# A change to a kernel

A Trainium2 kernel in Tile for eight cores. Each change is traced through the code before it is run; then its result is given, and at the end why.

## The inputs

From the reference program:

~~~python
kernel_name = 'mk_xattn_ffn_d1_seqx_r4_45e52d'
~~~

The reference program's inputs, by name, type and shape, before any split over the cores:

~~~text
x: bfloat16 [16, 112, 1024]
ctx_4096: bfloat16 [16, 375, 1024]
L0_xattn_wq: bfloat16 [1024, 1024]
L0_xattn_wk: bfloat16 [256, 1024]
L0_xattn_wv: bfloat16 [256, 1024]
L0_xattn_wo: bfloat16 [1024, 1024]
L0_xattn_ln_w: bfloat16 [1024]
L0_ffn_weight: bfloat16 [1024, 1024]
L0_ffn_bias: bfloat16 [1024]
L0_ffn_gate_w: bfloat16 [8, 1024]
L0_ffn_in_channel_scale: bfloat16 [8, 1024]
L0_ffn_out_channel_scale: bfloat16 [8, 1024]
~~~

## The kernel

This version passes the check below.

~~~python
import concourse.bass as bass
import concourse.tile as tile
from concourse import mybir
from concourse.libnrt import PhysicalAddress, get_dma_mask_from_physical, logical_to_physical_core_id
from concourse.masks import make_identity
BF = mybir.dt.bfloat16
F32 = mybir.dt.float32
ACT = mybir.ActivationFunctionType
ALU = mybir.AluOpType
AX = mybir.AxisListType
R8 = ("core_a", "core_b", "hbm")
def input_shard_spec():
    return {
        "x": (R8, None, None),
        "ctx_4096": (R8, None, None),
    }
def kernel(tc, ins, outs):
    nc = tc.nc
    out = outs[0]
    NB, Q, S, D = 2, 112, 375, 1024
    KT, ST = 8, 3
    SK = 125
    SCALE = 1.0 / (32.0 ** 0.5)
    x_d, c_d = ins["x"], ins["ctx_4096"]
    from contextlib import ExitStack
    with ExitStack() as es:
        sb = es.enter_context(tc.sbuf_pool(name="sb", bufs=1))
        wk = es.enter_context(tc.sbuf_pool(name="wk", bufs=2))
        rb_p = es.enter_context(tc.sbuf_pool(name="rb", bufs=1))
        pa = es.enter_context(tc.psum_pool(name="pa", bufs=2))
        ps = es.enter_context(tc.psum_pool(name="ps", bufs=3))
        es.enter_context(tc.manual_schedule(engines={mybir.EngineType.PE, mybir.EngineType.Activation, mybir.EngineType.DVE, mybir.EngineType.SP}))
        cflat = c_d.rearrange("b s d -> (b s) d")
        SP = 384
        COFF = [0, NB * S - SP]
        CSH = [0, S - (NB * S - SP)]
        cT = [sb.tile([128, KT, SP], BF, name=f"cT{b}") for b in range(NB)]
        wkT = sb.tile([128, KT, 256], BF, name="wkT")
        wvT = sb.tile([128, KT, 256], BF, name="wvT")
        wqN_t = rb_p.tile([128, 2, KT, 512], BF, tag="A", name="wqN")
        wqT_t = rb_p.tile([128, 2, KT, 512], BF, tag="B", name="wqT")
        woT = [sb.tile([128, KT, 512], BF, name=f"woT{h}") for h in range(2)]
        wfT = [sb.tile([128, KT, 512], BF, name=f"wfT{h}") for h in range(2)]
        x_sb = sb.tile([Q, NB, D], BF, name="x_sb")
        lnr = sb.tile([KT, 128], BF, name="lnr")
        gw = sb.tile([8, D], BF, name="gw")
        ics = sb.tile([8, D], BF, name="ics")
        ocs = sb.tile([8, D], BF, name="ocs")
        bias = sb.tile([Q, D], BF, name="bias")
        def ldT(eng, dst, src):
            eng.dma_start_transpose(out=dst, in_=src)
        wq_d, wk_d = ins["L0_xattn_wq"], ins["L0_xattn_wk"]
        ldT(nc.sync, wkT[:, 0:4, :], wk_d[:, 0:512])
        ldT(nc.sync, cT[0][:, 0:4, :], cflat[COFF[0]:COFF[0] + SP, 0:512])
        for b in range(NB):
            nc.sync.dma_start(out=x_sb[:, b, :], in_=x_d[b])
        ldT(nc.sync, wkT[:, 4:8, :], wk_d[:, 512:1024])
        ldT(nc.sync, cT[0][:, 4:8, :], cflat[COFF[0]:COFF[0] + SP, 512:1024])
        ldT(nc.sync, wvT[:], ins["L0_xattn_wv"][:, :])
        for h in range(2):
            for c in range(2):
                ldT(nc.sync, wqN_t[:, h, c * 4:c * 4 + 4, :], wq_d[h * 512:h * 512 + 512, c * 512:c * 512 + 512])
        ldT(nc.sync, cT[1][:], cflat[COFF[1]:COFF[1] + SP, :])
        for h in range(2):
            ldT(nc.sync, wfT[h][:], ins["L0_ffn_weight"][h * 512:(h + 1) * 512, :])
        for h in range(2):
            ldT(nc.sync, woT[h][:], ins["L0_xattn_wo"][h * 512:(h + 1) * 512, :])
        pid = nc.sync.partition_id()
        junk = sb.tile([128, 512], BF, name="junk")
        nc.vector.memset(junk[:], 0.0)
        ones = sb.tile([128, 32], BF, name="ones")
        nc.vector.memset(ones[:], 1.0)
        ident = sb.tile([128, 128], BF, name="ident")
        make_identity(nc, ident[:])
        nc.gpsimd.dma_start(out=lnr[:], in_=ins["L0_xattn_ln_w"].rearrange("(k p) -> k p", p=128))
        for late in (gw, ics, ocs, bias):
            nc.gpsimd.tensor_copy(late[0:1, 0:1], wqN_t[0:1, 1, 3, 0:1])
        nc.gpsimd.dma_start(out=gw[:], in_=ins["L0_ffn_gate_w"][:, :])
        nc.gpsimd.dma_start(out=ics[:], in_=ins["L0_ffn_in_channel_scale"][:, :])
        nc.gpsimd.dma_start(out=ocs[:], in_=ins["L0_ffn_out_channel_scale"][:, :])
        nc.gpsimd.dma_start(out=bias[:], in_=ins["L0_ffn_bias"][:].unsqueeze(0).to_broadcast([Q, D]))
        nc.scalar.preload_act_table_set("natural_log_exp_and_others")
        def warm(n, cols=512):
            pw = ps.tile([128, 512], F32, tag="sc", name="pw")
            for _ in range(n):
                nc.tensor.matmul(pw[:, :cols], lhsT=junk[:, 0:128], rhs=junk[:, :cols], start=True, stop=True)
        kT = sb.tile([128, 2, NB, S], BF, name="kT")
        v_sb = sb.tile([SK, NB * ST, 256], BF, name="v_sb")
        xnT = sb.tile([128, KT, NB, Q], BF, name="xnT")
        qT = sb.tile([128, 2, NB, 4, Q], BF, name="qT")
        attnT = sb.tile([128, NB, 8, Q], BF, name="attnT")
        gwT = sb.tile([128, KT, 8], BF, name="gwT")
        lnwf = sb.tile([128, KT], F32, name="lnwf")
        xfk = sb.tile([Q, NB, D], BF, name="xfk")
        x1k = sb.tile([Q, NB, D], F32, name="x1k")
        x1_a = sb.tile([Q, NB, D], F32, name="x1_a")
        st_a = sb.tile([Q, NB, 4, 6], F32, name="st_a")
        xfT_a = sb.tile([128, NB, KT, Q], BF, name="xfT_a")
        rb_a = sb.tile([Q, NB, 8], BF, name="rb_a")
        sm_a = sb.tile([Q, NB], F32, name="sm_a")
        mine = [sb.tile([Q, w], BF, name=f"mine{n}") for n, w in enumerate([256] * 8)]
        def kmm(pk, b, gh, ks):
            for k in ks:
                nc.tensor.matmul(pk[:], lhsT=wkT[:, k, gh * 128:(gh + 1) * 128], rhs=cT[b][:, k, CSH[b]:CSH[b] + S],
                                 start=(k == 0), stop=(k == KT - 1))
        def kproj(b, gh):
            pk = pa.tile([128, S], F32, tag="pa")
            kmm(pk, b, gh, range(KT))
            nc.vector.tensor_copy(kT[:, gh, b, :], pk[:])
        def vmm(b, t):
            c0 = CSH[b] + t * SK
            pv_ = pa.tile([SK, 256], F32, tag="pa")
            for k in range(KT):
                nc.tensor.matmul(pv_[:], lhsT=cT[b][:, k, c0:c0 + SK], rhs=wvT[:, k, :],
                                 start=(k == 0), stop=(k == KT - 1))
            return pv_
        def vproj(b, t, eng=None):
            pv_ = vmm(b, t)
            if eng == "a":
                nc.scalar.copy(v_sb[:, b * ST + t, :], pv_[:])
            else:
                nc.vector.tensor_copy(v_sb[:, b * ST + t, :], pv_[:])
        def mean_rstd(srcs, mul, eps):
            st = wk.tile([Q, 2, 6], F32, tag="st")
            for h in range(2):
                nc.vector.bn_stats(st[:, h, :], srcs[h])
            mv = wk.tile([Q, 2], F32, tag="mv")
            nc.vector.bn_aggr(mv[:], st[:].rearrange("p a b -> p (a b)"))
            rs = wk.tile([Q, 1], F32, tag="rs")
            nc.vector.tensor_scalar(rs[:], mv[:, 1:2], mul, eps, ALU.mult, ALU.add)
            nc.scalar.activation(rs[:], rs[:], ACT.Ln)
            nc.scalar.activation(rs[:], rs[:], ACT.Exp, scale=-0.5)
            return mv, rs
        def xstats():
            mv = wk.tile([Q, NB, 2], F32, tag="mvx")
            for b in range(NB):
                st_ = wk.tile([Q, 2, 6], F32, tag="st")
                for h in range(2):
                    nc.vector.bn_stats(st_[:, h, :], x_sb[:, b, h * 512:(h + 1) * 512])
                nc.vector.bn_aggr(mv[:, b, :], st_[:].rearrange("p a b -> p (a b)"))
            rs = wk.tile([Q, NB], F32, tag="rsx")
            nc.vector.tensor_scalar(rs[:], mv[:, :, 1], 1.0 + 1e-5, 1e-10, ALU.mult, ALU.add)
            nc.scalar.activation(rs[:], rs[:], ACT.Ln)
            nc.scalar.activation(rs[:], rs[:], ACT.Exp, scale=-0.5)
            return mv, rs
        def xnorm(b, mv, rs):
            xn = wk.tile([Q, D], BF, tag="xn")
            nc.vector.tensor_scalar(xn[:], x_sb[:, b, :], mv[:, b, 0:1], rs[:, b:b + 1], ALU.subtract, ALU.mult)
            return xn
        def xtr(b, xn):
            pt = ps.tile([128, KT, 128], BF, tag="sc", name="ptx")
            for k in range(KT):
                nc.tensor.transpose(pt[:, k, :Q], xn[:, k * 128:(k + 1) * 128], ident[:Q, :Q])
            nc.vector.tensor_copy(xnT[:, :, b, :], pt[:, :, :Q])
        def permute(gh, k, eng):
            o = wqT_t[:, gh, k, :].rearrange("p (r g d) -> p g r d", r=4, g=4)
            i = wqN_t[:, gh, k, :].rearrange("p (g r d) -> p g r d", r=4, g=4)
            if eng == "a":
                nc.scalar.activation(o, i, ACT.Copy, scale=lnwf[:, k:k + 1])
            else:
                nc.vector.tensor_scalar(o, i, lnwf[:, k:k + 1], None, ALU.mult)
        def qmm(dst, gh, r, ks):
            for k in ks:
                nc.tensor.matmul(dst, lhsT=wqT_t[:, gh, k, r * 128:r * 128 + 128], rhs=xnT[:, k],
                                 start=(k == 0), stop=(k == KT - 1))
        def qproj1(gh, r):
            pq = pa.tile([128, NB, Q], F32, tag="pa")
            qmm(pq[:], gh, r, range(KT))
            nc.vector.tensor_copy(qT[:, gh, :, r, :], pq[:])
        eTs = {}
        def score(b, gh, t):
            if (b, gh) not in eTs:
                eTs[b, gh] = wk.tile([SK, ST, 4, 4, Q], BF, tag="eT", name=f"eT{b}{gh}")
            eT = eTs[b, gh]
            scs = [ps.tile([SK, 2, 512], F32, tag="sc", name="sc") for _ in range(2)]
            for g in range(4):
                pr = slice(g * 32, g * 32 + 32)
                nc.tensor.matmul(scs[g // 2][:, g % 2, :4 * Q], lhsT=kT[pr, gh, b, t * SK:(t + 1) * SK],
                                 rhs=qT[pr, gh, b].rearrange("p r q -> p (r q)"), start=True, stop=True)
            for g2 in range(2):
                nc.scalar.activation(eT[:, t, g2 * 2:g2 * 2 + 2].rearrange("p g r q -> p g (r q)"),
                                     scs[g2][:, :, :4 * Q], ACT.Exp, scale=SCALE)
        def pv(b, gh, g2, late=False):
            eT = eTs[b, gh]
            if late:
                po = ps.tile([128, 2, 2 * Q], F32, tag="sc", name="po")
            else:
                po = pa.tile([128, 2, 2 * Q], F32, tag="pa", name="po")
            for t in range(ST):
                for r in range(4):
                    pr = slice(r * 32, r * 32 + 32)
                    nc.tensor.matmul(po[pr, 1, :], lhsT=ones[:SK, :], rhs=eT[:, t, 2 * g2:2 * g2 + 2, r, :],
                                     start=(t == 0), stop=(t == ST - 1), tile_position=(0, r * 32))
            for g in (2 * g2, 2 * g2 + 1):
                for t in range(ST):
                    for r in range(4):
                        pr = slice(r * 32, r * 32 + 32)
                        vc = (gh * 4 + g) * 32
                        nc.tensor.matmul(po[pr, 0, (g % 2) * Q:(g % 2 + 1) * Q], lhsT=v_sb[:, b * ST + t, vc:vc + 32], rhs=eT[:, t, g, r, :],
                                         start=(t == 0), stop=(t == ST - 1), tile_position=(0, r * 32))
            pos[b, gh, g2] = po
        pos = {}
        fbs = {}
        chk = sb.tile([128, 16], F32, name="chk")
        nc.gpsimd.memset(chk[:], 0.0)
        lden = sb.tile([128, 8, 2 * Q], F32, name="lden")
        rrs = sb.tile([128, 8, 2 * Q], F32, name="rrs")
        flag = sb.tile([1, 1], mybir.dt.int32, name="flag")
        all_chk = sb.tile([128, 8, 16], F32, name="all_chk")
        good = sb.tile([128, 1], BF, name="good")
        def guard_send():
            with tc.collective(replica_groups=[list(range(8))], shared_outs=[all_chk[:]], sems=1, stream="flag") as cc:
                inc = cc.remote_dma_broadcast_einops(all_chk[:], chk[:], remote_sem=cc.sems[0], repeat="R p f -> S p R f")
                cc.wait_inc(cc.sems[0], inc, acquire=[all_chk[:]])
        def any_flag():
            mx = wk.tile([128, 1], F32, tag="mx", name="mx")
            nc.vector.tensor_reduce(mx[:], all_chk[:].rearrange("p r f -> p (r f)"), AX.X, ALU.max)
            nc.vector.tensor_scalar(good[:], mx[:], 34.5, None, ALU.is_lt)
            pc = ps.tile([1, 1], F32, tag="sc", name="pc")
            nc.tensor.matmul(pc[:], lhsT=ones[:, 0:1], rhs=good[:], start=True, stop=True)
            nc.vector.tensor_scalar(flag[:], pc[:], 128 - 0.5, None, ALU.is_lt)
            return nc.values_load(flag[0:1, 0:1], min_val=0, max_val=1)
        def exact_attention(b):
            an = fbs["an"].rearrange("q (a g r d) -> q a g r d", a=2, g=4, r=4)
            kv = v_sb[:].rearrange("p (b t) (h g c) -> p b t h g c", b=NB, h=2, g=4)
            gm = fbs["gm"]
            bs = bass.ds(b, 1)
            with tc.For_i(0, 2, 1) as gh:
                hs = bass.ds(gh, 1)
                ks = fbs["ks"]
                nc.vector.tensor_copy(ks[:, :S], kT[:, hs, bs, :].rearrange("p a b s -> p (a b s)"))
                with tc.For_i(0, 4, 1) as r:
                    rs = bass.ds(r, 1)
                    qs = fbs["qs"]
                    nc.vector.tensor_copy(qs[:], qT[:, hs, bs, rs, :].rearrange("p a b c q -> p (a b c q)"))
                    with tc.For_i(0, 4, 1) as g:
                        gs = bass.ds(g, 1)
                        qm = fbs["qm"]
                        nc.vector.tensor_tensor(qm[:], qs[:], gm[:, gs].to_broadcast([128, Q]), ALU.mult)
                        sc = ps.tile([Q, 512], F32, tag="sc", name="sc")
                        nc.tensor.matmul(sc[:, :S], lhsT=qm[:], rhs=ks[:, :S], start=True, stop=True)
                        nm = wk.tile([Q, 1], F32, tag="nm", name="nm")
                        nc.vector.tensor_reduce(nm[:], sc[:, :S], AX.X, ALU.max)
                        nc.vector.tensor_scalar(nm[:], nm[:], -SCALE, None, ALU.mult)
                        p = fbs["p"]
                        sm = wk.tile([Q, 1], F32, tag="sm", name="sm")
                        nc.scalar.activation(p[:, :S], sc[:, :S], ACT.Exp, bias=nm[:], scale=SCALE, accum_out=sm[:])
                        nc.vector.reciprocal(sm[:], sm[:])
                        nc.vector.tensor_scalar(p[:, :S], p[:, :S], sm[:], None, ALU.mult)
                        pt = ps.tile([SK, ST, 128], BF, tag="sc", name="pt")
                        for t in range(ST):
                            nc.tensor.transpose(pt[:, t, :Q], p[:, t * SK:(t + 1) * SK], ident[:Q, :Q])
                        pT = fbs["pT"].rearrange("s (t q) -> s t q", t=ST)
                        nc.vector.tensor_copy(pT[:], pt[:, :, :Q])
                        po = ps.tile([Q, 32], F32, tag="sc", name="po")
                        for t in range(ST):
                            nc.tensor.matmul(po[:], lhsT=pT[:, t, :], rhs=kv[:, bs, t, hs, gs, :].rearrange("p a b c d -> p (a b c d)"),
                                             start=(t == 0), stop=(t == ST - 1))
                        nc.vector.tensor_copy(an[:, hs, gs, rs, :].rearrange("p a b c d -> p (a b c d)"), po[:])
            pt = ps.tile([128, KT, 128], BF, tag="sc", name="pt")
            af = fbs["an"]
            for k in range(KT):
                nc.tensor.transpose(pt[:, k, :Q], af[:, k * 128:(k + 1) * 128], ident[:Q, :Q])
            nc.vector.tensor_copy(attnT[:, bs, :, :].rearrange("p a k q -> p (a k) q"), pt[:, :, :Q])
        def exact_redo():
            fa = wk.tile([128, ST * 16 * Q], BF, tag="eT", name="fa")
            fb = wk.tile([128, ST * 8 * Q], F32, tag="eT", name="fb")
            o = 0
            for nme, n, w in (("an", Q, D), ("ks", 128, S + 1), ("qs", 128, Q), ("qm", 128, Q), ("p", Q, S + 1), ("pT", SK, ST * Q)):
                fbs[nme] = fa[0:n, o:o + w]
                o += w
            fbs["gm"] = fb[:, D:D + 4]
            nc.vector.tensor_reduce(fbs["gm"], ident[:].rearrange("p (g c) -> p g c", g=4), AX.X, ALU.add)
            with tc.For_i(0, NB, 1) as b:
                exact_attention(b)
            for b in range(NB):
                x1 = new_x1(b)
                for h in range(2):
                    pp = new_pp()
                    omm(pp, b, h * 512, range(KT))
                    oadd(pp, x1, b, h * 512)
                    ln_st(b, x1, h * 512)
                ln_rs(b)
                ln_act(b)
                for h in range(2):
                    ln_xf(b, x1, h)
                ln_x1b(b, x1)
                for h in range(2):
                    ffn_tr(b, h)
                for h in range(2):
                    ffn_xc(b, h)
                ffn_gate(b)
                ffn_sm(b)
                ffn_sum(b)
                ffn_rt(b)
                ffn_scale(b)
                for n in range(len(PIECES)):
                    if PIECES[n][0] == b:
                        ffn_mm(n)
                        ffn_fin(n)
            gather("redo")
            fbs.clear()
        def pvn_act(b, gh, g2, part=None):
            po = pos[b, gh, g2]
            n = (b * 2 + gh) * 2 + g2
            rr = rrs[:, n, :]
            if part != 1:
                nc.scalar.activation(lden[:, n, :], po[:, 1, :], ACT.Ln)
            if part == 0:
                return
            nc.scalar.activation(rr, lden[:, n, :], ACT.Exp, scale=-1.0)
            g0 = gh * 4 + g2 * 2
            nc.vector.tensor_tensor(attnT[:, b, g0:g0 + 2, :].rearrange("p g q -> p (g q)"), po[:, 0, :], rr, ALU.mult)
        def guard_max(h):
            nc.vector.tensor_reduce(chk[:, h:h + 1], lden[:, h * 4:h * 4 + 4, :].rearrange("p n q -> p (n q)"), AX.X, ALU.max, apply_absolute_value=True)
        def sign_act(h, k, n):
            nc.scalar.activation(wfT[h][:, k:k + n, :], wfT[h][:, k:k + n, :], ACT.Sign)
        def sign_cmp(eng, h, k, n):
            w = wfT[h][:, k:k + n, :]
            ng = wk.tile([128, n, 512], BF, tag="ng" + eng, name="ng")
            e = nc.vector if eng == "v" else nc.gpsimd
            e.tensor_scalar(ng[:], w, 0.0, None, ALU.is_lt)
            e.tensor_scalar(w, w, 0.0, None, ALU.is_gt)
            e.tensor_tensor(w, w, ng[:], ALU.subtract)
        def gates():
            pt = pa.tile([128, KT, 8], BF, tag="pa", name="pt")
            for k in range(KT):
                nc.tensor.transpose(pt[:, k, :], gw[:, k * 128:(k + 1) * 128], ident[:8, :8])
            nc.vector.tensor_copy(gwT[:], pt[:])
        def omm(pp, b, c0, ts, w=512):
            for t in ts:
                nc.tensor.matmul(pp, lhsT=attnT[:, b, t, :], rhs=woT[c0 // 512][:, t, c0 % 512:c0 % 512 + w],
                                 start=(t == 0), stop=(t == KT - 1))
        def oadd(pp, x1, b, c0, w=512):
            cs = slice(c0, c0 + w)
            nc.vector.tensor_tensor(x1[:, cs], pp, x_sb[:, b, cs], ALU.add)
        def new_x1(b):
            return x1_a[:, b]
        def new_pp():
            if fbs:
                return ps.tile([Q, 512], F32, tag="sc", name="pp")[:]
            return pa.tile([Q, 512], F32, tag="pa", name="pp")[:]
        st = [dict() for _ in range(NB)]
        def ln_st(b, x1, c0, w=512):
            nc.vector.bn_stats(st_a[:, b, c0 // w, :], x1[:, c0:c0 + w])
        def ln_rs(b, n=2):
            d = st[b]
            d["mv"] = wk.tile([Q, 2], F32, tag="mv", name="mv")
            nc.vector.bn_aggr(d["mv"][:], st_a[:, b, 0:n, :].rearrange("p a b -> p (a b)"))
            d["rs"] = wk.tile([Q, 1], F32, tag="rs", name="rs")
            nc.vector.tensor_scalar(d["rs"][:], d["mv"][:, 1:2], 1.0, 1e-5, ALU.mult, ALU.add)
        def ln_act(b):
            d = st[b]
            nc.scalar.activation(d["rs"][:], d["rs"][:], ACT.Ln)
            nc.scalar.activation(d["rs"][:], d["rs"][:], ACT.Exp, scale=-0.5)
        def ln_xf(b, x1, h):
            d = st[b]
            d["xf"] = xfk[:, b, :]
            d["x1b"] = x1k[:, b, :]
            d["xfT"], d["rb"], d["sm"] = xfT_a[:, b], rb_a[:, b], sm_a[:, b:b + 1]
            hs = slice(h * 512, h * 512 + 512)
            nc.vector.tensor_scalar(d["xf"][:, hs], x1[:, hs], d["mv"][:, 0:1], d["rs"][:], ALU.subtract, ALU.mult)
        def ln_x1b(b, x1, h=None):
            if h is None:
                nc.gpsimd.tensor_tensor(x1k[:, b, :], x1, bias[:], ALU.add)
            else:
                hs = slice(h * 512, h * 512 + 512)
                nc.vector.tensor_tensor(x1k[:, b, hs], x1[:, hs], bias[:, hs], ALU.add)
        def ffn_tr(b, h):
            d = st[b]
            d["pt", h] = ps.tile([128, 4, 128], BF, tag="sc", name="pt")
            for k in range(h * 4, h * 4 + 4):
                nc.tensor.transpose(d["pt", h][:, k - h * 4, :Q], d["xf"][:, k * 128:(k + 1) * 128], ident[:Q, :Q])
        def ffn_xc(b, h, act=False):
            d = st[b]
            o, i = d["xfT"][:, h * 4:h * 4 + 4], d["pt", h][:, :, :Q]
            if act:
                nc.scalar.copy(o, i)
            else:
                nc.vector.tensor_copy(o, i)
        def ffn_gate(b):
            d = st[b]
            pl = ps.tile([Q, 8], F32, tag="sc", name="pl")
            for k in range(KT):
                nc.tensor.matmul(pl[:], lhsT=d["xfT"][:, k, :], rhs=gwT[:, k, :], start=(k == 0), stop=(k == KT - 1))
            d["pl"] = pl
        def ffn_sm(b):
            d = st[b]
            pl = d["pl"]
            nm = wk.tile([Q, 1], F32, tag="nm", name="nm")
            nc.vector.tensor_reduce(nm[:], pl[:], AX.X, ALU.max, negate=True)
            nc.scalar.activation(d["rb"], pl[:], ACT.Exp, bias=nm[:], accum_out=d["sm"])
        def ffn_sum(b):
            d = st[b]
            sm = wk.tile([Q, 1], F32, tag="si", name="si")
            nc.vector.reciprocal(sm[:], d["sm"])
            d["s2"] = wk.tile([Q, 1], F32, tag="s2", name="s2")
            nc.vector.tensor_tensor(d["s2"][:], sm[:], sm[:], ALU.mult)
        def ffn_rt(b):
            d = st[b]
            pt = ps.tile([8, Q], BF, tag="sc", name="ptr")
            nc.tensor.transpose(pt[:], d["rb"], ident[:Q, :Q])
            d["rT"] = wk.tile([8, Q], BF, tag="rT", name="rT")
            nc.vector.tensor_copy(d["rT"][:], pt[:])
        def ffn_pi(b):
            d = st[b]
            d["pi"] = ps.tile([128, 2, 512], F32, tag="sc", name="pi")
            for k in range(KT):
                nc.tensor.matmul(d["pi"][:, k // 4, k % 4 * Q:(k % 4 + 1) * Q], lhsT=ics[:, k * 128:(k + 1) * 128], rhs=d["rT"][:], start=True, stop=True)
        def ffn_gT(b):
            d = st[b]
            d["gT"] = wk.tile([128, KT, Q], BF, tag="gT", name="gT")
            for k in range(0, KT, 2):
                nc.vector.tensor_tensor(d["gT"][:, k:k + 2, :].rearrange("p k q -> p (k q)"), d["pi"][:, k // 4, k % 4 * Q:(k % 4 + 2) * Q],
                                        d["xfT"][:, k:k + 2, :].rearrange("p k q -> p (k q)"), ALU.mult)
        def ffn_pz(b):
            d = st[b]
            pz = ps.tile([Q, 2, 512], F32, tag="sc", name="pz")
            for h in range(2):
                nc.tensor.matmul(pz[:, h, :], lhsT=d["rT"][:], rhs=ocs[:, h * 512:(h + 1) * 512], start=True, stop=True)
            d["osc"] = wk.tile([Q, 2, 512], F32, tag="osc", name="osc")
            for h in range(2):
                nc.scalar.activation(d["osc"][:, h, :], pz[:, h, :], ACT.Copy, scale=d["s2"][:])
        def ffn_scale(b):
            ffn_pi(b)
            ffn_gT(b)
            ffn_pz(b)
        PIECES = [(b, c, 256) for b in range(NB) for c in range(0, D, 256)]
        def ffn_mm(n, pool=None, ks=range(KT)):
            b, c0, w = PIECES[n]
            d = st[b]
            if ks[0] == 0:
                d["py", n] = pool.tile([Q, w], F32, tag="sc", name="py") if pool else pa.tile([Q, w], F32, tag="pa", name="py")
            for k in ks:
                nc.tensor.matmul(d["py", n][:], lhsT=d["gT"][:, k, :], rhs=wfT[c0 // 512][:, k, c0 % 512:c0 % 512 + w], start=(k == 0), stop=(k == KT - 1))
        def ffn_fa(n):
            b, c0, w = PIECES[n]
            d = st[b]
            d["ym", n] = wk.tile([Q, 512], F32, tag="ym", name="ym")
            nc.vector.tensor_tensor(d["ym", n][:, :w], d["py", n][:], d["osc"][:, c0 // 512, c0 % 512:c0 % 512 + w], ALU.mult)
        def ffn_fb(n, eng=None):
            b, c0, w = PIECES[n]
            (eng or nc.vector).tensor_tensor(mine[n][:], st[b]["ym", n][:, :w], st[b]["x1b"][:, c0:c0 + w], ALU.add)
        def ffn_fin(n):
            ffn_fa(n)
            ffn_fb(n)
        ov = out.rearrange("(r b) q d -> b q r d", b=NB)
        def gather(stream=None):
            every = []
            for b in range(NB):
                ev = rb_p.tile([Q, 7 * D], BF, tag="AB"[b], name=f"every{b}")
                for pb, c0, w in PIECES:
                    if pb == b:
                        every.append(ev[:, 7 * c0:7 * (c0 + w)].rearrange("q (r c) -> q r c", r=7))
            with tc.collective(replica_groups=[list(range(8))], shared_outs=every, sems=len(PIECES), stream=stream) as cc:
                for arm in tc.SwitchCoreId([mybir.EngineType.Pool], n=128):
                    r = arm.logical % 8
                    p0 = logical_to_physical_core_id(arm.logical - r)
                    pa0 = PhysicalAddress.from_phys(p0)
                    if r == 0:
                        cc.wait_entry_barrier(synchronizes=every)
                        for n in range(len(PIECES)):
                            cc.wait_inc(cc.sems[n], 3 * 16 + 4 * 8, acquire=[every[n]])
                    else:
                        m = get_dma_mask_from_physical(arm.pa.phys, p0)
                        for n in range(len(PIECES)):
                            cc.remote_dma(every[n][:, r - 1, :], mine[n][:], remote_sem=cc.sems[n], pid=pa0.pnc, routing_id=pa0.rid, dma_engine_mask=m)
            with tc.If(pid == 0):
                def own(n):
                    b, c0, w = PIECES[n]
                    nc.sync.dma_start(out=ov[b][:, 0, c0:c0 + w], in_=mine[n][:])
                def others(n):
                    b, c0, w = PIECES[n]
                    nc.sync.dma_start(out=ov[b][:, 1:8, c0:c0 + w], in_=every[n])
                for n in range(len(PIECES)):
                    own(n)
                    others(n)
        warm(8)
        pks = [pa.tile([128, S], F32, tag="pa", name=f"pk{gh}") for gh in range(2)]
        for gh in range(2):
            kmm(pks[gh], 0, gh, range(0, 4))
        pt = ps.tile([128, KT], BF, tag="sc", name="ptl")
        nc.tensor.transpose(pt[:], lnr[:], ident[:KT, :KT])
        nc.vector.tensor_copy(lnwf[:], pt[:])
        warm(10)
        mvx, rsx = xstats()
        for gh in range(2):
            kmm(pks[gh], 0, gh, range(4, 8))
            nc.scalar.copy(kT[:, gh, 0, :], pks[gh][:])
        xn0 = xnorm(0, mvx, rsx)
        xn1 = xnorm(1, mvx, rsx)
        xtr(0, xn0)
        xtr(1, xn1)
        vproj(0, 0, "a")
        for k in range(4):
            permute(0, k, "v")
        pqs = [ps.tile([128, 2, 512], F32, tag="sc", name=f"pq{i}") for i in range(2)]
        for k in range(4):
            for r in range(4):
                qmm(pqs[r // 2][:, r % 2, :NB * Q], 0, r, [k])
        for k in range(4, KT):
            permute(0, k, "vvav"[k - 4])
        for k in range(4, 6):
            for r in range(4):
                qmm(pqs[r // 2][:, r % 2, :NB * Q], 0, r, [k])
        for r in range(4):
            for k in range(6, KT):
                qmm(pqs[r // 2][:, r % 2, :NB * Q], 0, r, [k])
        pv1 = vmm(0, 1)
        for i in range(2):
            o = qT[:, 0, :, 2 * i:2 * i + 2, :].rearrange("p b r q -> p r b q")
            i_ = pqs[i][:, :, :NB * Q].rearrange("p r (b q) -> p r b q", b=NB)
            if i == 0:
                nc.vector.tensor_copy(o, i_)
            else:
                nc.scalar.copy(o, i_)
        nc.vector.tensor_copy(v_sb[:, 1, :], pv1[:])
        x1s = [None, None]
        L = lambda f, *a: (lambda: f(*a))
        def perm1():
            for k in range(KT):
                permute(1, k, "v")
        def sg(eng, *ix):
            def f():
                for i in ix:
                    if eng == "h":
                        sign_cmp("v", i // 8, i % 8, 1)
                    elif eng == "a":
                        sign_act(i // 4, (i % 4) * 2, 2)
                    else:
                        sign_cmp(eng, i // 4, (i % 4) * 2, 2)
            return f
        pk10 = [None]
        def kp_a():
            pk10[0] = pa.tile([128, S], F32, tag="pa", name="pk10")
            kmm(pk10[0], 1, 0, range(0, 3))
        def kp_b():
            kmm(pk10[0], 1, 0, range(3, 8))
            nc.vector.tensor_copy(kT[:, 0, 1, :], pk10[0][:])
        def kp1():
            pk10[0] = pa.tile([128, S], F32, tag="pa", name="pk11")
            kmm(pk10[0], 1, 1, range(KT))
        def kp1e():
            nc.vector.tensor_copy(kT[:, 1, 1, :], pk10[0][:])
        pp0 = [None, None]
        def o0a():
            x1s[0] = new_x1(0)
            pp0[0] = new_pp()
            omm(pp0[0], 0, 0, range(0, 4))
        def o0b():
            omm(pp0[0], 0, 0, range(4, 8))
            oadd(pp0[0], x1s[0], 0, 0)
            ln_st(0, x1s[0], 0)
        def o0c():
            pp0[1] = new_pp()
            omm(pp0[1], 0, 512, range(0, 4))
        def o0d():
            omm(pp0[1], 0, 512, range(4, 8))
            oadd(pp0[1], x1s[0], 0, 512)
            ln_st(0, x1s[0], 512)
            ln_rs(0)
            ln_x1b(0, x1s[0])
        fills = {
            0: [perm1, L(vproj, 0, 2)], 1: [L(qproj1, 1, 0), L(qproj1, 1, 1)], 2: [L(qproj1, 1, 2), L(qproj1, 1, 3), kp_a],
            3: [kp_b],
            4: [sg("v", 0), L(pv, 0, 0, 0), L(vproj, 1, 0), L(pvn_act, 0, 0, 0), sg("g", 5, 6)],
            5: [L(pv, 0, 0, 1), kp1, sg("v", 1), L(pvn_act, 0, 0, 1), kp1e],
            6: [L(vproj, 1, 1), L(pv, 0, 1, 0), sg("v", 2), L(pvn_act, 0, 1, 0)],
            7: [L(vproj, 1, 2), L(pv, 0, 1, 1), sg("h", 6), L(pvn_act, 0, 1, 1)],
            8: [sg("h", 7), o0a, gates],
            9: [L(guard_max, 0), o0b], 10: [o0c], 11: [o0d, L(pv, 1, 0, 0), L(pv, 1, 0, 1)],
        }
        for n in range(12):
            score(n // 6, (n // 3) % 2, n % 3)
            for f in fills.get(n, []):
                f()
        pvn_act(1, 0, 0)
        ln_act(0)
        pv(1, 1, 0, True)
        ln_xf(0, x1s[0], 0)
        ln_xf(0, x1s[0], 1)
        pvn_act(1, 0, 1)
        pv(1, 1, 1, True)
        ffn_tr(0, 0)
        ffn_tr(0, 1)
        pvn_act(1, 1, 0)
        ffn_xc(0, 0)
        ffn_xc(0, 1)
        x1 = new_x1(1)
        pp2 = [new_pp(), new_pp()]
        omm(pp2[0], 1, 0, range(0, 2))
        ffn_gate(0)
        omm(pp2[0], 1, 0, range(2, 4))
        pvn_act(1, 1, 1)
        ffn_sm(0)
        sg("a", 4)()
        ffn_sum(0)
        ffn_rt(0)
        guard_max(1)
        omm(pp2[0], 1, 0, range(4, 6))
        sg("a", 7)()
        ffn_scale(0)
        omm(pp2[0], 1, 0, range(6, 8))
        oadd(pp2[0], x1, 1, 0)
        guard_send()
        ffn_mm(0, ps)
        pp2[1] = (pp2[1][:, 0:256], ps.tile([Q, 256], F32, tag="sc", name="pp3")[:])
        omm(pp2[1][0], 1, 512, range(KT), 256)
        ln_st(1, x1, 0, 256)
        ln_st(1, x1, 256, 256)
        ffn_fa(0)
        ffn_fb(0, nc.gpsimd)
        oadd(pp2[1][0], x1, 1, 512, 256)
        ln_st(1, x1, 512, 256)
        omm(pp2[1][1], 1, 768, range(KT), 256)
        oadd(pp2[1][1], x1, 1, 768, 256)
        ln_st(1, x1, 768, 256)
        ln_rs(1, 4)
        ffn_mm(1)
        ln_act(1)
        ffn_fa(1)
        ln_xf(1, x1, 0)
        ln_xf(1, x1, 1)
        ffn_mm(2)
        ffn_mm(3, None, range(0, 4))
        ffn_tr(1, 0)
        ffn_tr(1, 1)
        ffn_xc(1, 0)
        ffn_xc(1, 1)
        ffn_fb(1)
        ffn_mm(3, None, range(4, 8))
        ffn_gate(1)
        ffn_fa(2)
        ffn_sm(1)
        warm(2)
        ffn_fb(2)
        ffn_sum(1)
        ffn_rt(1)
        warm(1)
        ffn_pi(1)
        ffn_fa(3)
        ffn_gT(1)
        warm(2)
        ffn_fb(3)
        ln_x1b(1, x1, 0)
        ffn_mm(4, None, range(0, 4))
        ffn_pz(1)
        ffn_mm(4, None, range(4, 8))
        ffn_fin(4)
        ln_x1b(1, x1, 1)
        for n in range(5, 8):
            ffn_mm(n)
            ffn_fin(n)
        gather()
        fv = any_flag()
        with tc.If(fv > 0):
            exact_redo()
~~~

## The check

Each version is built for the chip and then run in the instruction-level simulator with its race detector on. The run must end, and the outputs must be finite and agree with the reference within bounds. A version can fail by a data race, a semaphore race, a deadlock, NaN or inf, wrong values, a read of memory that it has not written, or a refusal by the build. The simulator fills memory that was never written with NaN and refuses most reads of bytes that still belong to an earlier tile. Tile gives a tile its slot at its first write; tiles of one tag take their slots in the order in which the code first writes them, while other ready work may be reordered; a deadlock over slots is found when the kernel is built.

## Change 1, to the kernel above

~~~diff
--- before.py
+++ after.py
@@ -472,9 +472,14 @@
                 def others(n):
                     b, c0, w = PIECES[n]
                     nc.sync.dma_start(out=ov[b][:, 1:8, c0:c0 + w], in_=every[n])
-                for n in range(len(PIECES)):
+                for n in range(5):
                     own(n)
-                    others(n)
+                    if n < 4:
+                        others(n)
+                for n in range(5, 8):
+                    own(n)
+                    others(n - 1)
+                others(7)
         warm(8)
         pks = [pa.tile([128, S], F32, tag="pa", name=f"pk{gh}") for gh in range(2)]
         for gh in range(2):
@@ -603,29 +608,29 @@
         omm(pp2[0], 1, 0, range(6, 8))
         oadd(pp2[0], x1, 1, 0)
         guard_send()
-        ffn_mm(0, ps)
         pp2[1] = (pp2[1][:, 0:256], ps.tile([Q, 256], F32, tag="sc", name="pp3")[:])
         omm(pp2[1][0], 1, 512, range(KT), 256)
         ln_st(1, x1, 0, 256)
         ln_st(1, x1, 256, 256)
-        ffn_fa(0)
-        ffn_fb(0, nc.gpsimd)
         oadd(pp2[1][0], x1, 1, 512, 256)
         ln_st(1, x1, 512, 256)
         omm(pp2[1][1], 1, 768, range(KT), 256)
         oadd(pp2[1][1], x1, 1, 768, 256)
         ln_st(1, x1, 768, 256)
         ln_rs(1, 4)
+        ffn_mm(0)
+        ln_act(1)
+        ffn_fa(0)
+        ffn_fb(0, nc.gpsimd)
         ffn_mm(1)
-        ln_act(1)
-        ffn_fa(1)
         ln_xf(1, x1, 0)
         ln_xf(1, x1, 1)
         ffn_mm(2)
-        ffn_mm(3, None, range(0, 4))
+        ffn_mm(3, ps, range(0, 4))
         ffn_tr(1, 0)
         ffn_tr(1, 1)
         ffn_xc(1, 0)
+        ffn_fa(1)
         ffn_xc(1, 1)
         ffn_fb(1)
         ffn_mm(3, None, range(4, 8))
~~~

### Trace

1. Hunks in order.
 - `gather`, SP stores: the order of the 16 `nc.sync.dma_start` calls changes; buffers `mine[n]`, `every[n]`, `ov`.
 - `ffn_mm(0, ps)` leaves its place before `pp3`. It becomes `ffn_mm(0)` after `ln_rs(1, 4)`, so `py0` moves from tag "sc" to tag "pa".
 - `ffn_fa(0)` and `ffn_fb(0, nc.gpsimd)` move after `ln_act(1)`; they touch `ym`, `osc`, `x1k` and `mine[0]`.
 - `ffn_mm(3, ...)` takes `ps` for its first half, so `py3` moves from "pa" to "sc".
 - `ffn_fa(1)` moves between `ffn_xc(1, 0)` and `ffn_xc(1, 1)`.

2. Store order. The first loop runs n=0..4. It gives own0, others0, own1, others1, own2, others2, own3, others3, own4; `if n < 4` drops others4. The second loop gives own5, others4 (n-1=4), own6, others5, own7, others6. Then comes others7. That is eight own and eight others, each index once, so every column of `ov` is still written. The slices `0` and `1:8` are disjoint, so the own and the others store of a piece do not meet on the same DRAM bytes.

3. Could SP stall in a cycle through this order? own5 waits only for `ffn_fb(5)` on DVE. others4 waits for `cc.wait_inc(cc.sems[4], 3 * 16 + 4 * 8, acquire=[every[4]])` on Pool, which is fed by peers sending `mine[4]`. In the first `gather`, no peer send waits for an SP store of core 0. Counts, `acquire` lists and semaphores are untouched. The later `gather("redo")` uses the same function, and its overwrite of `mine` and reuse of tags "A" and "B" follow accesses of tiles, which Tile orders whatever the order of the stores. Closed.

4. PSUM budget. "pa" has 2 slots of at most one bank (the largest, [128, 2, 2Q] F32, is 1792 bytes). "sc" has 3 slots of two banks. The total is 2 + 6 = 8 banks, unchanged. `py3` is [112, 256] F32, 1024 bytes, which fits at the start of a "sc" slot inside one bank. `py0` fits a "pa" slot likewise.

5. "pa" chain after the change: pp2[0], pp2[1], py0, py1, py2, py4 and so on.
 - pp2[0] is freed by `oadd(pp2[0], x1, 1, 0)`, and pp2[1] by `oadd(pp2[1][0], x1, 1, 512, 256)`. Both DVE reads come before `ln_rs(1, 4)`.
 - PE runs omm for pp2[1][0], omm for pp3, mm0, mm1, mm2. py0 takes pp2[0]'s slot and py1 takes pp2[1]'s.
 - mm2 needs a slot, and the first release is py0's, by `ffn_fa(0)`.

6. Does `ffn_fa(0)` on DVE depend on anything PE does after mm2? DVE order is oadd(768), ln_st, ln_rs, fa0, ln_xf twice, xc(1,0), fa1, xc(1,1), fb1. fa0 reads `d["py", 0]` from mm0 and `osc` from `ffn_pz(0)`, both earlier on their engines. So py0 is released before DVE reaches anything that needs mm2.

7. Would fa1, placed after xc(1,0), close a cycle? xc(1,0) needs tr(1,0), which on PE follows mm2 and the first half of mm3. If mm3 still took "pa" it would need fa1 (py1) or fa2 (py2), both behind xc(1,0). The new line `ffn_mm(3, ps, range(0, 4))` takes "sc" instead. mm2 needs only fa0, so PE reaches tr(1,0) without fa1. Closed by that argument.

8. "sc" chain: pl(0), ptr(0), pi(0), pz(0), pp3, py3, pt(1,0), pt(1,1), pl(1), pw, ptr(1), pw, pi(1), then fa3 ends py3.
 - At py3's first write, pi(0) is freed by `ffn_gT(0)`, and pp3 by the oadd at 768. pz(0) is freed by the ACT copies into `osc`, the first of which fa0 itself already waits for. All are ahead of the point of need.
 - py3 then holds one slot until `ffn_fa(3)`, leaving two slots for the tiles between.

9. Two-slot run, with slots X and Y: pt(1,0) in X, pt(1,1) in Y. pl(1) needs X, freed by xc(1,0). pw of `warm(2)` needs Y, freed by xc(1,1), which sits behind fa1, and fa1 needs only mm1. ptr(1) needs pl(1) freed by the ACT Exp of `ffn_sm(1)`, or pw freed by PE. The next pw has PE's own release or the `rT` copy. pi(1) needs `rT`, whose DVE copy is before fa3, so it has a slot as well. Live tiles besides py3 never need to exceed two.

10. Would pl(1) have to take py3's slot, as the third tile after it? With strict rotation it would. fa3 comes after `ffn_sm(1)` on DVE, and that reads pl(1), so there would be a cycle. The scheduler is described as allocating slots from a free pool, and a tile takes its slot at its first write. pt(1,0)'s slot is free once xc(1,0) has finished, so pl(1) takes that. Under that rule no cycle exists, though this is the narrowest point.

11. After fa3: DVE does gT(1), freeing pi(1); warm(2) and pz(1) find slots. mm4 in "pa" needs py1 or py2; fa1 and fa2 both precede gT(1), which mm4 needs anyway. mm5 to mm7 alternate with `ffn_fin`, as each fa frees the older tile.

12. Accumulation of py3 in two halves. k=0 has `start`, k=7 has `stop`. Between them PE writes only pt(1,0) and pt(1,1), in other slots and so other banks. The Trainium skill's PSUM page says a start clears bits over the bank of its own output, so py3's partial sum survives. The second call has `ks[0] == 4`, keeps `d["py", 3]` and ignores `None` as pool. In the redo, `ffn_mm(n)` starts at k=0 and makes fresh tiles.

13. "ym" has 2 slots: ym0 at fa0, ym1 at fa1, ym2 at fa2 needs fb0 or fb1. fb1 on DVE precedes fa2, and fb0 on Pool waits for fa0 and `ln_x1b(0, ...)`. Pool may hold the `guard_send` wait first. That wait needs every core's `chk`, whose last write is `guard_max(1)`, ahead of all moved work and independent of fb0. No cross-core cycle forms.

14. Moved reads. fa0 reads `osc`(0); "osc" has two buffers and only pz(1), much later, makes another. mm0 reads gT(0), also one of two, and `wfT[0]`, whose signing was issued earlier. fb0 writes `mine[0]` before `gather()` is issued, so the sends follow it. fa1 takes one PSUM input and one SBUF input on DVE, which is legal. Pool's fb0 uses SBUF only (`ym`, `x1k`, `mine`), so it does not meet the ban on PSUM.

15. ACT order is unchanged: `ln_act(1)` still follows `ln_rs(1, 4)`, and fa0 touches no tile of it. Values are the same arithmetic in another order of pieces, with no changed rounding.

16. Forecast: the risk is the slot held by py3 across pt(1,0), pt(1,1) and pl(1). It closes because `ffn_xc(1, 0)` returns a slot to the free pool before `ffn_gate(1)` needs one. The "pa" side closes on `ffn_fa(0)` ahead of `ln_xf`. No race or missing write was found; a pass is expected.

Verdict before the run: it passes the check (chance of passing: 88 in 100).

### Result

The version passed the check.

## Why change 1 passed

A near version deadlocked:

~~~text
concourse.bass_interp.DeadlockException: Deadlock detected!
Tile py_1067 (needed by I-1068, InstMatmult from kernel.py::435) is waiting for a slot of tag 'pa' of pool 'pa' (bufs=2); all of that tag's slots are held by py_1047, py_1058.
If the tiles on a line above must be live at the same time, raise bufs= for their tag or give some of them another tag.
Core 0, ins I-1069, InstMatmult from kernel.py::435 deadlocked waiting for instruction I-1068, InstMatmult from kernel.py::435 to start in instruction I-1069
Core 0, ins I-1070, InstMatmult from kernel.py::435 deadlocked waiting for instruction I-1069, InstMatmult from kernel.py::435 to start in instruction I-1070
[cut]
~~~

From that version to this one:

~~~diff
--- before.py
+++ after.py
@@ -627,5 +627,5 @@
         ln_xf(1, x1, 1)
         ffn_mm(2)
-        ffn_mm(3, None, range(0, 4))
+        ffn_mm(3, ps, range(0, 4))
         ffn_tr(1, 0)
         ffn_tr(1, 1)
~~~

The change issues `ffn_fa(1)` after `ffn_xc(1, 0)`. On DVE, `py1` is therefore released only after a copy that needs `ffn_tr(1, 0)`, and PE reaches that transpose only after `ffn_mm(2)` and the first half of `ffn_mm(3)`.

`pa` has two slots. `ffn_fa(0)`, ahead of `ln_xf`, frees the one that `ffn_mm(2)` takes, so `py1` and `py2` then fill the pool. The line that keeps it right is `ffn_mm(3, ps, range(0, 4))`: `py3` goes to tag "sc", where earlier slots come free without any DVE work behind the transposes.

The near version differs only there, with `None`. Its message says `py_1067` waits at I-1068 while `py_1047` and `py_1058` hold both "pa" slots. These are likely `py3`, `py1` and `py2`: from 1047, one tile, eight matmuls and two `ln_xf` instructions reach 1058; one tile and eight matmuls reach 1067. The release of either holder, `ffn_fa(1)` or `ffn_fa(2)`, stands behind `ffn_xc(1, 0)`, closing a cycle.

The rule, from the message and the code: on an engine whose order `manual_schedule` fixes, a tile cannot take a slot whose release depends on a later instruction of the engine that is waiting. The build found it, so no program exists.

On a chip. No chip run of this version is shown, and a pass in the simulator leaves that open.

The trace in hindsight. The forecast was right, and step 7 decided it: it named the cycle that the near version shows. The pass settles the doubt of steps 9 and 10 about `py3` holding one "sc" slot.

False details, none bearing on the result:
- Step 3, "`cc.wait_inc(...)` on Pool": by default it executes nothing; later accesses of `every[4]` wait. "own5 waits only for `ffn_fb(5)`": on SP it also stands behind others3.
- Step 4, "the largest ... is 1792 bytes": `new_pp` makes [Q, 512] F32, 2048 bytes, still one bank.
- Step 13, "Pool may hold the `guard_send` wait": the declared wait holds no engine.
- Step 14, "only pz(1), much later, makes another": `exact_redo` also calls `ffn_scale`, which makes `osc`.

To carry over. When a PSUM read is moved behind a copy that needs a transpose, check whether a matmul ahead of that transpose on PE needs the slot which the read frees. If it does, raise `bufs=` for its tag, take that tile from a tag whose slots come free without it, or leave the read ahead of the copy.
